# A change to a kernel

A Trainium2 kernel in raw Bass. Each change is traced through the code before it is run; then its result is given, and at the end why.

## The inputs

From the reference program:

~~~python
kernel_name = 'mk_prb_d1_jaxref_r4_a3a1dd'
~~~

The reference program's inputs, by name, type and shape:

~~~text
L0_attn_x: float32 [2, 2048, 256]
L0_attn_Wqk_t: float32 [256, 256]
L0_attn_Wv_t: float32 [256, 256]
L0_attn_Wo_t: float32 [256, 256]
L0_attn_tau_t: float32 [16, 1, 1]
L0_attn_Wqk_c: float32 [256, 256]
L0_attn_Wv_c: float32 [256, 256]
L0_attn_Wo_c: float32 [256, 256]
L0_attn_tau_c: float32 [8, 1, 1]
L0_attn_ln1_w: float32 [256]
L0_attn_ln1_b: float32 [256]
L0_attn_ln2_w: float32 [256]
L0_attn_ln2_b: float32 [256]
L0_attn_gamma1: float32 [256]
L0_attn_gamma2: float32 [256]
L0_ffn_router_W: float32 [256, 8]
L0_ffn_router_b: float32 [8]
L0_ffn_W1: float32 [8, 256, 1024]
L0_ffn_b1: float32 [8, 1024]
L0_ffn_W2: float32 [8, 1024, 256]
L0_ffn_b2: float32 [8, 256]
~~~

## The kernel

This version passes the check below. Parts that the changes do not touch are left out, as marked.

~~~python
from contextlib import ExitStack
import numpy as np
import concourse.bass as bass
from concourse import mybir
F32 = mybir.dt.float32
BF16 = mybir.dt.bfloat16
I32 = mybir.dt.int32
U32 = mybir.dt.uint32
ALU = mybir.AluOpType
ACT = mybir.ActivationFunctionType
AX = mybir.AxisListType
P = 128
EPS = 1e-5
def at_least(eng, sem, value):
    if isinstance(value, int) and value <= 0:
        return
    eng.wait_ge(sem, value)
def apart(eng):
    eng.nop(nofuse=True)
def build(nc, x, Wqk_t, Wv_t, Wo_t, tau_t, Wqk_c, Wv_c, Wo_c, tau_c, ln1_w, ln1_b, ln2_w, ln2_b,
          gamma1, gamma2, router_W, router_b, W1, b1, W2, b2, out):
    NB, S, D = x.shape
# ... lines 23 to 26 left out
    NE, _, F = W1.shape
    KC = D // P
    FC = F // P
    TOK = NB * S
    TILES = TOK // P
    TB = S // P
    GT = 4
    GROUPS = TILES // GT
# ... lines 35 to 37 left out
    SLOT_TILES = (TOK - NE) // P + NE
# ... lines 39 to 46 left out
    x_slots = nc.dram_tensor("x_slots", [SLOT_TILES * P, D], F32).ap()
    y_slots = nc.dram_tensor("y_slots", [SLOT_TILES * P, D], F32).ap()
    xn_rows = nc.dram_tensor("xn_rows", [P, TILES, D], F32).ap()
    b1_cols = nc.dram_tensor("b1_cols", [NE, P, FC], F32).ap()
    with ExitStack() as ctx:
        def sb(name, shape, dt=F32):
            return ctx.enter_context(nc.sbuf_tensor(name, shape, dt))
        def sem(name):
            return ctx.enter_context(nc.semaphore(name))
        ps = ctx.enter_context(nc.psum_tensor("ps", [P, 8, 512], F32))
        XNW = sb("XNW", [P, 3 * 2 * KC * F])
        XN = XNW[:, 0:TILES * D].rearrange("p (t d) -> p t d", t=TILES)
        XN_REST = XNW[:, TILES * D:]
# ... lines 60 to 63 left out
        YG = Vflat[:, 0:TILES * D].rearrange("p (t d) -> p t d", t=TILES)
# ... lines 65 to 83 left out
        gate = sb("gate", [P, TILES])
        pos_u = sb("pos_u", [P, TILES], U32)
        emap = sb("emap", [1, SLOT_TILES], I32)
# ... lines 87 to 96 left out
        def views(area):
            at = [0]
            def take(shape, dt=F32):
# ... lines 100 to 103 left out
                assert at[0] <= area.shape[1], at[0]
# ... lines 105 to 142 left out
        lg = take([TILES, NE])
        ex = take([TILES, NE])
        mask = take([TILES, NE])
        cnt = take([TILES, NE])
        cum = take([TILES, NE])
        s32 = take([4, TILES])
        s8 = take([6, NE])
        s8i = take([NE]).bitcast(I32)
        io_i = take([SLOT_TILES]).bitcast(I32)
        io_k = take([SLOT_TILES])
        ek = take([SLOT_TILES, NE])
        ek1 = take([SLOT_TILES])
# ... lines 155 to 157 left out
        b1T = take([NE * FC])
# ... lines 159 to 213 left out
        def fill_stack(sp, i, hh):
            r0 = i * 2 * DH + hh * DH
            for k in range(6):
                sp.dma_start(stat[k * DH:(k + 1) * DH, hh], q_parts[STAT_PARTS[k], bass.ds(r0, DH), :]
                             ).then_inc(stack_loaded[hh], 16)
                sp.dma_start(mov[k * DH:(k + 1) * DH, hh], q_parts[MOV_PARTS[k], bass.ds(r0, DH), :]
                             ).then_inc(stack_loaded[hh], 16)
            w = w_parts[:, bass.ds(i * 2 + hh, 1), :].rearrange("c h n -> (c h) n")
            sp.dma_start(stat[AUX + 3:AUX + 6, hh], w).then_inc(stack_loaded[hh], 16)
            sp.dma_start(mov[AUX:AUX + 3, hh], w).then_inc(stack_loaded[hh], 16)
        def fill_v(i, hh):
            nc.gpsimd.tensor_copy(scale[:, hh:hh + 1], tau_e[:, bass.ds(2 * i + hh, 1)]).then_inc(scale_set, 1)
            nc.gpsimd.tensor_copy(Vh[:, hh], V[:, bass.ds(2 * i + hh, 1)].rearrange("p h m d -> p (h m) d")
# ... lines 227 to 229 left out
        with nc.Block() as block:
            @block.sync
            def _(sp):
                def load_x(G, par):
                    at_least(sp, xn_ready, G - 1)
# ... lines 235 to 268 left out
                sp.dma_start(b1row[0:NE * FC], b1.rearrange("e (c p) -> (e c) p", p=P)).then_inc(turned_loaded, 16)
                with sp.Fori(1, GROUPS // 2 - 1) as it:
# ... lines 271 to 288 left out
            def _(pool):
# ... lines 290 to 298 left out
                nc.gpsimd.iota(io_i[0:1], pattern=[[1, SLOT_TILES]], base=0, channel_multiplier=0).then_inc(pool_step, 1)
# ... lines 300 to 339 left out
                def group(G, par, first=False, last=False):
# ... lines 341 to 343 left out
                    if not first:
                        back(G - 1, 1 - par)
                rstd1(0, 0)
                group(0, 0, first=True)
                group(1, 1)
                with pool.Fori(1, GROUPS // 2 - 1) as it:
# ... lines 350 to 358 left out
            def _(dve):
# ... lines 360 to 374 left out
                def make_xn(G, par):
# ... lines 376 to 379 left out
                    at_least(dve, xn_kept[par], 32 * (G // 2))
                    at_least(dve, tr_ready, 4 * (G - 1))
# ... lines 382 to 402 left out
                def back(G, par):
                    dve.wait_ge(q_taken, 2 * G + 2)
                    at_least(dve, q_split, G)
# ... lines 406 to 410 left out
                def group(G, par, first=False, last=False):
# ... lines 412 to 415 left out
                    if not first:
# ... lines 417 to 420 left out
                group(0, 0, first=True)
# ... lines 422 to 427 left out
                with dve.Fori(1, GROUPS // 2 - 1) as it:
# ... lines 429 to 433 left out
                nc.vector.tensor_tensor(lg, ps[:, 2, 0:TILES * NE].rearrange("p (t e) -> p t e", e=NE),
                                        rb.unsqueeze(1).broadcast_to([P, TILES, NE]), ALU.add).then_inc(lg_ready, 1)
# ... lines 436 to 445 left out
            def _(act):
                def group(G, par):
                    for k in range(4):
                        act.wait_ge(tr_ready, 4 * G + k + 1)
                        if k == 0:
                            at_least(act, router_done, G - 1)
                        if k == 2:
                            at_least(act, v_ready, 2 * (G - 1))
# ... lines 454 to 458 left out
                    at_least(act, parts_stored[par], PART_DMAS * 16 * (G // 2))
                    for M in range(KC):
                        act.wait_ge(q_ready, 2 * G + M + 1)
                        if M == 0:
                            at_least(act, rest_ready, G)
                            at_least(act, w_ready, G)
# ... lines 465 to 474 left out
                    at_least(act, w_split, G)
# ... lines 476 to 480 left out
                with act.Fori(1, GROUPS // 2) as it:
# ... lines 482 to 484 left out
                nc.scalar.copy(b1T, ps[:, 0, 0:NE * FC]).then_inc(b1_copied, 1)
                nc.scalar.copy(wvcT[:, :, :], ps[:, 1].rearrange("p (a b) -> p a b", a=KC))
            @block.tensor
            def _(pe):
                def turn(G, par):
                    for k in range(4):
# ... lines 491 to 495 left out
                        at_least(pe, tr_taken, 4 * G + k - 1)
# ... lines 497 to 500 left out
                def products(G, par):
# ... lines 502 to 509 left out
                    for M in range(KC):
                        at_least(pe, q_taken, 2 * (G - 1) + M + 1)
# ... lines 512 to 515 left out
                    for k in range(2):
                        at_least(pe, v_taken, 2 * (G - 1) + k + 1)
# ... lines 518 to 524 left out
                    at_least(pe, w_taken, G)
# ... lines 526 to 534 left out
                with pe.Fori(1, GROUPS // 2) as it:
# ... lines 536 to 540 left out
                nc.tensor.transpose(ps[:, 0, 0:NE * FC], b1row[0:NE * FC], ident[0:NE * FC, 0:NE * FC])
# ... lines 542 to 545 left out
                last.then_inc(b1_turned, 1)
        take_w = views(XNW[:, :])
        w1s = take_w([3, KC, F])
        w2s = take_w([3, FC, D])
        b1s = take([3, FC])
        b2s = take([3, D])
        xs = take([3, D])
        hT = take([FC, P])
        take_s = views(spare)
        xsT = take_s([3, KC, P])
# ... lines 556 to 563 stand in the diff
        tile_loaded = [sem(f"tile_loaded{k}") for k in range(3)]
        logits_ready = sem("logits_ready")
        probs_ready = sem("probs_ready")
        av_done = sem("av_done")
        o_cleared = sem("o_cleared")
        o_copied = sem("o_copied")
        rec_ready = sem("rec_ready")
        ring_ready = sem("ring_ready")
        ring_taken = sem("ring_taken")
        y_ready = sem("y_ready")
        y_taken = sem("y_taken")
# ... lines 575 to 596 stand in the diff
                    uses += [("o", 0, 0)]
                steps.append(uses)
            return steps
        def use_numbers(uses_by_step):
            table, k = {}, 0
            for uses in uses_by_step:
                for u in uses:
                    table[u] = k
                    k += 1
            return table
        def bank(i, k):
            first = 0 if isinstance(i, int) and i == 0 else 1
            return RING + (first + k) % 2
        x_again = [sem("x_again0"), sem("x_again1")]
        xn_back = sem("xn_back")
        with nc.Block() as block:
            @block.sync
            def _(sp):
# ... lines 615 to 623 stand in the diff
                    get(xs[:, tt], x_slots[bass.ds(n * P, P), :])
                    get(w1s[:, tt], W1[bass.ds(e, 1)].rearrange("e (c p) f -> p (e c) f", p=P))
                    get(b1s[:, tt], b1_cols[bass.ds(e, 1)].rearrange("e p c -> (e p) c"))
                    get(w2s[:, tt], W2[bass.ds(e, 1)].rearrange("e (c p) n -> p (e c) n", p=P))
                    get(b2s[:, tt], b2[bass.ds(e, 1), :].broadcast_to([P, D]))
                sp.wait_ge(zero_made, 1)
                sp.dma_start(x_slots.rearrange("(k p) d -> p k d", p=P),
                             zero.unsqueeze(1).broadcast_to([P, SLOT_TILES, D])).then_inc(slots_zeroed, 16)
                for dst, src in ((wo, Wo_t), (wqkc, Wqk_c), (woc, Wo_c)):
                    sp.dma_start(dst[:, :, :], src.rearrange("(c p) n -> p c n", p=P)).then_inc(late_loaded, 16)
                for dst, src in ((l2w, ln2_w), (l2b, ln2_b), (g1r, gamma1), (g2r, gamma2)):
                    sp.dma_start(dst[:, :], src.partition_broadcast(P)).then_inc(late_loaded, 16)
                for h in range(CH):
                    c, r = h // 4, h % 4
                    sp.dma_start(tauc[r * CD:(r + 1) * CD, c:c + 1],
                                 tau_c.rearrange("h a b -> h (a b)")[h:h + 1, :].broadcast_to([CD, 1])
# ... lines 640 to 667 stand in the diff
            @block.gpsimd
            def _(pool):
                def copy_v(i, hh):
# ... lines 671 to 678 stand in the diff
                pool.wait_ge(slots_zeroed, 16)
                for par in range(2):
                    pool.wait_ge(xn_kept[par], 32 * GROUPS // 2)
                for t in range(TILES):
                    if t == TILES // 2:
                        copy_v(1, 0)
# ... lines 685 to 703 stand in the diff
                    for s in range(STEPS):
                        g = STEPS * i + s
                        if route and s == 2:
                            act.wait_ge(logits_shifted, 1)
                            nc.scalar.activation(ex, lg, ACT.Exp).then_inc(logits_exp, 1)
                        if s % TB == 0:
                            act.wait_ge(scale_set, 2 * i + s // TB + 1)
                        for half in range(2):
                            act.wait_ge(logits_ready, 2 * g + half + 1)
                            if half == 0:
                                at_least(act, av_done, g - 1)
                            nc.scalar.activation(probs[:, s % 2, half * 1024:(half + 1) * 1024],
                                                 ps[:, 2 * half:2 * half + 2].rearrange("p a b -> p (a b)"),
                                                 ACT.Exp, scale=scale[:, s // TB:s // TB + 1]
                                                 ).then_inc(probs_ready, 1)
                body(0, route=True)
                with act.Fori(1, PAIRS) as i:
                    body(i)
            @block.vector
            def _(dve):
                nc.vector.memset(ps[:, AV], 0.0).then_inc(o_cleared, 1)
                def take_o(i, hh):
# ... lines 726 to 736 stand in the diff
                    nc.vector.tensor_tensor(
# ... lines 738 to 745 stand in the diff
                            take_o(i - 1, 1)
                        if s == TB:
                            take_o(i, 0)
                        for u in uses[s]:
# ... lines 750 to 767 stand in the diff
                    n[0] += 1
                    ins.then_inc(dve_route_step, 1)
                    dve.wait_ge(dve_route_step, n[0])
                def over_experts(v):
                    return v.unsqueeze(2).broadcast_to([P, TILES, NE])
                def over_tiles(v):
                    return v.unsqueeze(1).broadcast_to([P, TILES, NE])
                mx, sm, pm, idx = (s32[:, k] for k in range(4))
                dve.wait_ge(lg_ready, 1)
                mark(nc.vector.tensor_reduce(mx, lg, AX.X, ALU.max))
# ... lines 778 to 791 left out
                mark(nc.vector.tensor_copy(cnt, ps[:, Y, TILES * NE:2 * TILES * NE].rearrange("p (t e) -> p t e", e=NE)))
                for e in range(NE):
                    last = nc.vector.tensor_tensor_scan(cum[:, :, e], ones[:, 0:TILES], cnt[:, :, e], 0.0,
                                                        ALU.mult, ALU.add)
                mark(last)
                mark(nc.vector.tensor_scalar(s8[:, 1], cum[:, TILES - 1], float(P - 1), None, ALU.add))
# ... lines 798 to 805 left out
                mark(nc.vector.tensor_tensor(cum, ps[:, Y, 0:TILES * NE].rearrange("p (t e) -> p t e", e=NE), cum, ALU.add))
                mark(nc.vector.tensor_tensor(cum, cum, mask, ALU.mult))
                mark(nc.vector.tensor_reduce(mx, cum, AX.X, ALU.add))
                ends = s8[0:1, 3].unsqueeze(1).broadcast_to([1, SLOT_TILES, NE])
                mark(nc.vector.tensor_tensor(ek[0:1], io_k[0:1].unsqueeze(2).broadcast_to([1, SLOT_TILES, NE]), ends,
                                             ALU.is_ge))
                mark(nc.vector.tensor_reduce(ek1[0:1], ek[0:1], AX.X, ALU.add))
                mark(nc.vector.tensor_scalar(ek1[0:1], ek1[0:1], float(NE - 1), None, ALU.min))
                mark(nc.vector.tensor_copy(emap[:, :], ek1[0:1]))
                nc.vector.tensor_copy(pos_u[:, :], mx).then_inc(routed, 1)
                dve.wait_ge(late_loaded, 16 * N_LATE)
                mark(nc.vector.tensor_tensor(wo[:, :, :], wo[:, :, :],
# ... lines 818 to 831 stand in the diff
                    hh, m = s // TB, s % TB
                    g = STEPS * i + s
                    if m == 0:
                        pe.wait_ge(stack_loaded[hh], 16 * STACK_DMAS * (i + 1))
                    for half in range(2):
                        at_least(pe, probs_ready, 2 * g + half - 1)
                        for j in range(2):
                            q0 = (2 * half + j) * 512
                            last = nc.tensor.matmul(ps[:, 2 * half + j], stat[:, hh, m * P:(m + 1) * P],
                                                    mov[:, hh, q0:q0 + 512], start=True, stop=True)
                        last.then_inc(logits_ready, 1)
                def values(i, s):
                    hh, m = s // TB, s % TB
                    g = STEPS * i + s
                    if m == 0:
                        pe.wait_ge(v_copied, 2 * i + hh + 1)
                        at_least(pe, o_copied, 2 * i + hh)
                    pe.wait_ge(probs_ready, 2 * g + 2)
                    for j in range(NCHUNK):
                        last = nc.tensor.matmul(ps[32 * j:32 * j + VW, AV], Vh[:, hh, m],
                                                probs[:, s % 2, j * 512:(j + 1) * 512],
                                                start=(m == 0), stop=(m == TB - 1), tile_position=(0, 32 * j))
                    last.then_inc(av_done, 1)
                def turn_o(i, k, hh, shift):
                    pe.wait_ge(o_copied, 2 * (i + shift) + hh + 1)
                    for c in range(4):
# ... lines 858 to 865 stand in the diff
                            logits(i, s + 1)
                        elif not last_one:
                            logits(i + 1, 0)
                        if route and s == 10:
                            pe.wait_ge(mask_ready, 1)
                            picks, n = mask.rearrange("p t e -> p (t e)"), TILES * NE
# ... lines 872 to 901 stand in the diff
                                ins.then_inc(y_ready, 1)
# ... lines 903 to 916 stand in the diff
        AT = take([2, KC, GN])
        a2g = take([2, GT, D])
        a2T = take([KC, TOK])
        a2s = At.rearrange("p g t (c n) -> p g (t c n)", c=KC).rearrange("p g (c n) -> p g c n", c=KC)
        take_m = views(XN_REST)
        gram = take_m([NB, KC, D])
        t1 = take_m([NB, KC, D])
        rr = take_m([NB, KC, D])
        mb = take_m([NB, KC, D])
        pblk = take([NB, KC, P])
        dd = take([NB, KC, CD])
        dm = take([NB, KC, CD])
        ll = take([NB, KC, CD])
        c4 = take([NB, 3, KC])
        T_BANK, D_BANK, R_BANK, M_BANK = (6, 5), (7, 7), (4, 4), (6, 5)
        FIN = (2, 0)
        def use_a(G):
            return 0 if isinstance(G, int) and G == 0 else 4 * G - 2
        def use_a2(G):
            return 4 * G + 2 if isinstance(G, int) and G == GROUPS - 1 else 4 * G + 4
        gathered = [sem("gathered0"), sem("gathered1")]
        at_copied = sem("at_copied")
        ring3_ready = sem("ring3_ready")
        ring3_taken = sem("ring3_taken")
        wo_ready = sem("wo_ready")
        x1_ready = sem("x1_ready")
        c_step = sem("c_step")
        var3_ready = sem("var3_ready")
        rstd3_ready = sem("rstd3_ready")
        a2_ready = sem("a2_ready")
        expert_added = sem("expert_added")
        x_added = sem("x_added")
        gram_cleared = sem("gram_cleared")
        gram_done = sem("gram_done")
        gram_copied = sem("gram_copied")
        corner_turned = sem("corner_turned")
        t_ready = sem("t_ready")
        t_copied = sem("t_copied")
        dots_ready = sem("dots_ready")
# ... lines 956 to 961 stand in the diff
        r_ready = sem("r_ready")
        r_copied = sem("r_copied")
        m_ready = sem("m_ready")
        mb_ready = sem("mb_ready")
        staged = sem("staged")
        fin_ready = sem("fin_ready")
        fin_taken = sem("fin_taken")
        out_stored = sem("out_stored")
        with nc.Block() as block:
            @block.sync
            def _(sp):
                def load(G, par):
                    sp.wait_ge(x_added, G - 1)
# ... lines 975 to 978 left out
                with sp.Fori(1, GROUPS // 2) as it:
                    for par in range(2):
                        load(2 * it + par, par)
                with sp.Fori(0, GROUPS) as G:
                    store(G)
                sp.wait_ge(out_stored, 16 * GROUPS)
            @block.gpsimd
            def _(pool):
                def rstd(G, par):
# ... lines 988 to 994 stand in the diff
                for G in range(GROUPS):
                    rstd(G, G % 2)
                    for t in range(G * GT, (G + 1) * GT):
                        nc.gpsimd.indirect_dma_start(YG[:, t], None, y_slots,
                                                     bass.IndirectOffsetOnAxis(ap=pos_u[:, t:t + 1], axis=0)
                                                     ).then_inc(gathered[G % 2], 16)
                    if G > 0:
                        add_x(G - 1, (G - 1) % 2)
                add_x(GROUPS - 1, 1)
            @block.scalar
            def _(act):
                def stage_a(G, par):
                    b, t0 = G // GB, (G % GB) * GT
                    if not isinstance(G, int) or G >= 2:
                        act.wait_ge(ring3_ready, 4 * G - 8)
                    for t in range(GT):
                        last = nc.scalar.copy(
                            At[:, par, t].rearrange("p (h d) -> p h d", h=H),
                            A[:, bass.ds(b * H, H), bass.ds(t0 + t, 1)].rearrange("p h t d -> p (h t) d"))
                    last.then_inc(at_copied, 1)
                def take_at(G, par):
                    for c in range(KC):
                        act.wait_ge(ring3_ready, use_a(G) + c + 1)
                        if c == 0:
                            at_least(act, wo_ready, 2 * (G - 1))
# ... lines 1020 to 1043 left out
                def stage_f(G, par):
                    at_least(act, fin_ready, 2 * (G - 1))
# ... lines 1046 to 1050 left out
                with act.Fori(1, GROUPS // 2 - 1) as it:
# ... lines 1052 to 1057 left out
                take_gram(1)
                exp_of(0)
                take_t(1)
                take_r(0)
                stage_f(0, 0)
                stage_f(1, 1)
                exp_of(1)
                take_r(1)
                with act.Fori(1, GROUPS // 2) as it:
                    for par in range(2):
# ... lines 1068 to 1086 stand in the diff
                    for k in range(2):
                        dve.wait_ge(wo_ready, 2 * G + k + 1)
                        xv = XN[:, bass.ds(G * GT + 2 * k, 2)]
                        nc.vector.tensor_tensor(xv, ps[:, 2 + k].rearrange("p (t d) -> p t d", t=2), xv,
                                                ALU.add).then_inc(x1_ready, 1)
                    dve.wait_ge(x1_ready, 2 * G + 2)
                    apart(dve)
                    for t in range(GT):
                        last = nc.vector.bn_stats(st1[:, par, t], tile(XN, G, t))
                    last.then_inc(c_step, 1)
                    step(1)
                    for t in range(GT):
                        last = nc.vector.bn_aggr(mv1[:, par, t], st1[:, par, t])
# ... lines 1100 to 1107 stand in the diff
                        last = nc.vector.tensor_scalar(a2g[:, par, t], tile(XN, G, t), mv1[:, par, t, 0:1],
                                                       rs1[:, par, t:t + 1], ALU.subtract, ALU.mult)
                    last.then_inc(c_step, 1)
                    step(3)
                    nc.vector.tensor_tensor(a2g[:, par], a2g[:, par], l2w[:, :].unsqueeze(1).broadcast_to(rows),
                                            ALU.mult).then_inc(c_step, 1)
                    step(4)
                    nc.vector.tensor_tensor(a2g[:, par], a2g[:, par], l2b[:, :].unsqueeze(1).broadcast_to(rows),
                                            ALU.add).then_inc(a2_ready, 1)
                n = [0]
# ... lines 1118 to 1144 left out
                def probabilities(b):
                    l = ll[:, b]
                    dve.wait_ge(alg_exp, b + 1)
                    mark(nc.vector.tensor_reduce(c4[:, b, 2], l, AX.X, ALU.add))
                    mark(nc.vector.reciprocal(c4[:, b, 2], c4[:, b, 2]))
                    for r in range(P // CD):
                        q = slice(r * CD, (r + 1) * CD)
                        last = nc.vector.tensor_tensor(pblk[q, b, :, q], l[q],
                                                       c4[q, b, 2].unsqueeze(2).broadcast_to([CD, KC, CD]), ALU.mult)
                    last.then_inc(p_ready, 1)
                def fold(b):
                    dve.wait_ge(m_ready, b + 1)
                    nc.vector.tensor_tensor(mb[:, b], ps[:, M_BANK[b]].rearrange("p (c n) -> p c n", c=KC),
# ... lines 1158 to 1170 stand in the diff
                        normed(2 * it + par, par)
                normed(GROUPS - 2, 0)
# ... lines 1173 to 1185 stand in the diff
                with dve.Fori(1, GROUPS // 2) as it:
                    for par in range(2):
                        final(2 * it + par, par)
            @block.tensor
            def _(pe):
                def attn_out(G, par):
                    pe.wait_ge(at_copied, G + 1)
                    for c in range(KC):
                        at_least(pe, ring3_taken, use_a(G) + c - 1)
                        for t in range(GT):
# ... lines 1196 to 1199 left out
                    for k in range(2):
                        at_least(pe, x1_ready, 2 * (G - 1) + k + 1)
# ... lines 1202 to 1207 left out
                def gram_of(G, par):
                    b = G // GB
                    pe.wait_ge(a2_ready, G + 1)
# ... lines 1211 to 1235 left out
                def product_dots(b):
                    pe.wait_ge(t_copied, b + 1)
                    at_least(pe, alg_shifted, b)
# ... lines 1239 to 1248 left out
                def product_r(b):
                    pe.wait_ge(p_ready, b + 1)
                    at_least(pe, r_copied, b)
                    for c in range(KC):
                        last = nc.tensor.matmul(ps[:, R_BANK[b], c * D:(c + 1) * D], pblk[:, b, c], woc[:, c],
# ... lines 1254 to 1262 left out
                def finals(G, par):
                    b = G // GB
                    pe.wait_ge(staged, G + 1)
                    for k in range(2):
                        at_least(pe, fin_taken, 2 * (G - 2) + k + 1)
# ... lines 1268 to 1281 left out
                with pe.Fori(1, GROUPS // 2 - 1) as it:
# ... lines 1283 to 1303 left out
                with pe.Fori(1, GROUPS // NB // 2) as it:
# ... lines 1305 to 1307 left out
                with pe.Fori(GROUPS // NB // 2, GROUPS // 2) as it:
# ... lines 1309 to 1331 left out
~~~

## The check

Each version is built for the chip and then run in the instruction-level simulator with its race detector on. The run must end, and the outputs must be finite and agree with the reference within bounds. A version can fail by a data race, a semaphore race, a deadlock, NaN or inf, wrong values, a read of memory that it has not written, or a refusal by the build. The simulator fills memory that was never written with NaN and refuses most reads of bytes that still belong to an earlier tile.

## Change 1, to the kernel above

~~~diff
--- before.py
+++ after.py
@@ -556,8 +556,7 @@
         ysb = take_s([3, D])
         PAIRS = NB * H // 2
         STEPS = 2 * TB
-        FIRST = PAIRS - SLOT_TILES // 3
-        assert SLOT_TILES == 3 * (PAIRS - FIRST)
+        SPLIT = 3 * PAIRS - 2 - SLOT_TILES
         SUBS = 10
         TILE_DMAS = 5
         AV, Y, RING = 4, 5, 6
@@ -575,22 +574,35 @@
         y_stored = [sem(f"y_stored{k}") for k in range(3)]
         scattered = sem("scattered")
         a_ready = sem("a_ready")
-        def ring_base(i, experts):
+        def tile_number(i, tt, tiles):
+            return 2 * (i - 1) + tt if tiles == 2 else 2 * (SPLIT - 1) + 3 * (i - SPLIT) + tt
+        assert tile_number(PAIRS, 0, 3) == SLOT_TILES
+        def tiles_before(i, tt):
+            return i - 1 if tt < 2 else i - SPLIT
+        def free_at(i, tt, tiles):
+            if isinstance(i, int) and tiles_before(i, tt) == 0:
+                return 0
+            before = 2 if isinstance(i, int) and i == SPLIT else tiles
+            return tile_number(i - 1, tt, before) + 1
+        def ring_base(i, tiles):
             if isinstance(i, int) and i == 0:
                 return 0
-            if not experts:
-                return 2 * i - 1
-            return 2 * FIRST - 1 + 32 * (i - FIRST)
-        def plan(i, experts):
+            if tiles == 2:
+                return 1 + 22 * (i - 1)
+            return 1 + 22 * (SPLIT - 1) + 32 * (i - SPLIT)
+        def place(tiles, s):
+            first = 0 if tiles == 3 else STEPS - 2 * SUBS
+            tt = (s - first) // SUBS
+            return (tt, (s - first) % SUBS) if 0 <= tt < tiles else (None, None)
+        def plan(i, tiles):
             steps = []
             for s in range(STEPS):
                 uses = []
-                if experts and s < 3 * SUBS:
-                    sub = s % SUBS
-                    if sub == 0:
-                        uses += [("x", s // SUBS, 0), ("x", s // SUBS, 1)]
-                    elif sub <= FC:
-                        uses += [("h", s // SUBS, sub - 1)]
+                tt, sub = place(tiles, s)
+                if sub == 0:
+                    uses += [("x", tt, 0), ("x", tt, 1)]
+                elif tt is not None and sub <= FC:
+                    uses += [("h", tt, sub - 1)]
                 if s == 1 and not (isinstance(i, int) and i == 0):
                     uses += [("o", 1, -1)]
                 if s == TB + 1:
@@ -615,9 +627,9 @@
                 def load_stack(i, hh):
                     at_least(sp, logits_ready, 2 * (STEPS * (i - 1) + TB * (hh + 1)))
                     fill_stack(sp, i, hh)
-                def load_tile(i, tt):
-                    n = 3 * (i - FIRST) + tt
-                    at_least(sp, y_taken, n - 2)
+                def load_tile(i, tt, tiles):
+                    n = tile_number(i, tt, tiles)
+                    at_least(sp, y_taken, free_at(i, tt, tiles))
                     e = sp.value_load(emap[0:1, bass.ds(n, 1)], min_val=0, max_val=NE - 1)
                     def get(dst, src):
                         sp.dma_start(dst, src).then_inc(tile_loaded[tt], 16)
@@ -640,28 +652,33 @@
                                  ).then_inc(late_loaded, 16)
                 for par in range(2):
                     sp.wait_ge(parts_stored[par], PART_DMAS * 16 * GROUPS // 2)
-                for i in range(FIRST - 1):
-                    load_stack(i + 1, 0)
-                    load_stack(i + 1, 1)
+                load_stack(1, 0)
+                load_stack(1, 1)
                 sp.wait_ge(routed, 1)
                 sp.wait_ge(b1_stored, 16)
                 sp.wait_ge(scattered, 16 * TILES)
-                for tt in range(3):
-                    load_tile(FIRST, tt)
-                load_stack(FIRST, 0)
-                load_stack(FIRST, 1)
-                def ahead(i):
-                    load_tile(i + 1, 0)
+                load_tile(1, 0, 2)
+                load_tile(1, 1, 2)
+                with sp.Fori(1, SPLIT - 1) as i:
                     load_stack(i + 1, 0)
-                    load_tile(i + 1, 1)
-                    load_tile(i + 1, 2)
+                    load_tile(i + 1, 0, 2)
                     load_stack(i + 1, 1)
-                with sp.Fori(FIRST, PAIRS - 1) as i:
-                    ahead(i)
+                    load_tile(i + 1, 1, 2)
+                load_tile(SPLIT, 2, 3)
+                load_stack(SPLIT, 0)
+                load_tile(SPLIT, 0, 3)
+                load_stack(SPLIT, 1)
+                load_tile(SPLIT, 1, 3)
+                with sp.Fori(SPLIT, PAIRS - 1) as i:
+                    load_tile(i + 1, 0, 3)
+                    load_stack(i + 1, 0)
+                    load_tile(i + 1, 1, 3)
+                    load_tile(i + 1, 2, 3)
+                    load_stack(i + 1, 1)
                 for G in (0, 1):
                     sp.dma_start(xg[:, G], xt[:, G * GT:(G + 1) * GT, :]).then_inc(x_again[G], 16)
                 for tt, groups in ((0, (0, 1, 6, 7)), (1, (2, 3)), (2, (4, 5))):
-                    sp.wait_ge(y_taken, 3 * (PAIRS - 1 - FIRST) + tt + 1)
+                    sp.wait_ge(y_taken, tile_number(PAIRS - 1, tt, 3) + 1)
                     for G in groups:
                         at = slice(G * GT, (G + 1) * GT)
                         sp.dma_start(XN[:, at], xn_rows[:, at]).then_inc(xn_back, 16)
@@ -671,8 +688,8 @@
                     at_least(pool, av_done, STEPS * (i - 1) + TB * (hh + 1))
                     apart(pool)
                     fill_v(i, hh)
-                def store_y(i, tt):
-                    n = 3 * (i - FIRST) + tt
+                def store_y(i, tt, tiles):
+                    n = tile_number(i, tt, tiles)
                     pool.wait_ge(y_taken, n + 1)
                     pool.dma_start(y_slots[bass.ds(n * P, P), :], ysb[:, tt]).then_inc(y_stored[tt], 16)
                 pool.wait_ge(routed, 1)
@@ -685,19 +702,21 @@
                     nc.gpsimd.indirect_dma_start(x_slots, bass.IndirectOffsetOnAxis(ap=pos_u[:, t:t + 1], axis=0),
                                                  XN[:, t], None).then_inc(scattered, 16)
                 copy_v(1, 1)
-                for i in range(2, FIRST + 1):
-                    copy_v(i, 0)
-                    copy_v(i, 1)
-                with pool.Fori(FIRST, PAIRS - 1) as i:
-                    store_y(i, 0)
+                with pool.Fori(1, SPLIT) as i:
                     copy_v(i + 1, 0)
-                    store_y(i, 1)
-                    store_y(i, 2)
+                    store_y(i, 0, 2)
+                    store_y(i, 1, 2)
+                    copy_v(i + 1, 1)
+                with pool.Fori(SPLIT, PAIRS - 1) as i:
+                    store_y(i, 0, 3)
+                    copy_v(i + 1, 0)
+                    store_y(i, 1, 3)
+                    store_y(i, 2, 3)
                     copy_v(i + 1, 1)
                 for tt in range(3):
-                    store_y(PAIRS - 1, tt)
+                    store_y(PAIRS - 1, tt, 3)
                 for tt in range(3):
-                    pool.wait_ge(y_stored[tt], 16 * (PAIRS - FIRST))
+                    pool.wait_ge(y_stored[tt], 16 * tiles_before(PAIRS, tt))
             @block.scalar
             def _(act):
                 def body(i, route=False):
@@ -726,11 +745,11 @@
                     head = 2 * i + hh
                     dve.wait_ge(av_done, TB * (head + 1))
                     nc.vector.tensor_copy(osb[:, hh], ps[:, AV]).then_inc(o_copied, 1)
-                def norm(i, experts, use, hh, shift):
+                def norm(i, tiles, use, hh, shift):
                     head = 2 * (i + shift) + hh
                     k = use[("o", hh, shift)]
                     t4 = ps[:, bank(i, k)].rearrange("p (k j c) -> p j k c", k=4, j=NCHUNK)
-                    dve.wait_ge(ring_ready, ring_base(i, experts) + k + 1)
+                    dve.wait_ge(ring_ready, ring_base(i, tiles) + k + 1)
                     r = rec[:, hh].rearrange("p (j k) -> p j k", j=NCHUNK)
                     nc.vector.reciprocal(r, t4[:, :, :, DH]).then_inc(rec_ready, 1)
                     dve.wait_ge(rec_ready, head + 1)
@@ -738,8 +757,8 @@
                         A[:, bass.ds(head, 1)].rearrange("p h (j k) d -> p (h j) k d", j=NCHUNK),
                         t4[:, :, :, 0:DH], r.unsqueeze(3).broadcast_to([P, NCHUNK, 4, DH]), ALU.mult
                     ).then_inc(ring_taken, 1)
-                def body(i, experts):
-                    uses = plan(i, experts)
+                def body(i, tiles):
+                    uses = plan(i, tiles)
                     use = use_numbers(uses)
                     for s in range(STEPS):
                         if s == 0 and not (isinstance(i, int) and i == 0):
@@ -750,18 +769,18 @@
                             kind, a, b = u
                             k = use[u]
                             if kind == "o":
-                                norm(i, experts, use, a, b)
+                                norm(i, tiles, use, a, b)
                                 continue
-                            dve.wait_ge(ring_ready, ring_base(i, experts) + k + 1)
+                            dve.wait_ge(ring_ready, ring_base(i, tiles) + k + 1)
                             if kind == "x":
                                 nc.vector.tensor_copy(xsT[:, a, b], ps[:, bank(i, k), 0:P]).then_inc(ring_taken, 1)
                             else:
                                 nc.vector.tensor_scalar(hT[:, b], ps[:, bank(i, k), 0:P], b1s[:, a, b:b + 1], 0.0,
                                                         ALU.add, ALU.max).then_inc(ring_taken, 1)
-                        if experts and s < 3 * SUBS and s % SUBS == SUBS - 1:
-                            tt = s // SUBS
-                            dve.wait_ge(y_ready, 3 * (i - FIRST) + tt + 1)
-                            at_least(dve, y_stored[tt], 16 * (i - FIRST))
+                        tt, sub = place(tiles, s)
+                        if sub == SUBS - 1:
+                            dve.wait_ge(y_ready, tile_number(i, tt, tiles) + 1)
+                            at_least(dve, y_stored[tt], 16 * tiles_before(i, tt))
                             nc.vector.tensor_tensor(ysb[:, tt], ps[:, Y, 0:D], b2s[:, tt], ALU.add).then_inc(y_taken, 1)
                 n = [0]
                 def mark(ins):
@@ -818,14 +837,15 @@
                                              g1r[:, :].unsqueeze(1).broadcast_to([P, KC, D]), ALU.mult))
                 mark(nc.vector.tensor_scalar(tauc[:, :], tauc[:, :], CQ_SCALE, None, ALU.mult))
                 mark(nc.vector.tensor_reduce(diag[:, :], ident[:, :].rearrange("p (a b) -> p b a", b=CD), AX.X, ALU.add))
-                body(0, False)
-                with dve.Fori(1, FIRST) as i:
-                    body(i, False)
-                body(FIRST, True)
-                with dve.Fori(FIRST + 1, PAIRS) as i:
-                    body(i, True)
+                body(0, 0)
+                body(1, 2)
+                with dve.Fori(2, SPLIT) as i:
+                    body(i, 2)
+                body(SPLIT, 3)
+                with dve.Fori(SPLIT + 1, PAIRS) as i:
+                    body(i, 3)
                 take_o(PAIRS - 1, 1)
-                norm(PAIRS, True, {("o", 1, -1): 0}, 1, -1)
+                norm(PAIRS, 3, {("o", 1, -1): 0}, 1, -1)
             @block.tensor
             def _(pe):
                 def logits(i, s):
@@ -858,8 +878,8 @@
                         last = nc.tensor.transpose(ps[:, bank(i, k), c * P:(c + 1) * P],
                                                    osb[:, hh, c * P:(c + 1) * P], ident[:, :])
                     last.then_inc(ring_ready, 1)
-                def body(i, experts, last_one=False, route=False):
-                    uses = plan(i, experts)
+                def body(i, tiles, last_one=False, route=False):
+                    uses = plan(i, tiles)
                     use = use_numbers(uses)
                     for s in range(STEPS):
                         if s + 1 < STEPS:
@@ -872,30 +892,30 @@
                             nc.tensor.matmul(ps[:, Y, 0:n], tri, picks, start=True, stop=True)
                             nc.tensor.matmul(ps[:, Y, n:2 * n], ones[:, :], picks, start=True, stop=True
                                              ).then_inc(ranks_ready, 1)
-                        sub, tt = s % SUBS, s // SUBS
+                        tt, sub = place(tiles, s)
                         for u in uses[s]:
                             kind, a, b = u
                             k = use[u]
-                            at_least(pe, ring_taken, ring_base(i, experts) + k - 1)
+                            at_least(pe, ring_taken, ring_base(i, tiles) + k - 1)
                             if kind == "o":
                                 turn_o(i, k, a, b)
                             elif kind == "x":
                                 if b == 0:
-                                    pe.wait_ge(tile_loaded[a], 16 * TILE_DMAS * (i - FIRST + 1))
+                                    pe.wait_ge(tile_loaded[a], 16 * TILE_DMAS * (tiles_before(i, a) + 1))
                                 nc.tensor.transpose(ps[:, bank(i, k), 0:P], xs[:, a, b * P:(b + 1) * P],
                                                     ident[:, :]).then_inc(ring_ready, 1)
                             else:
                                 if b == 0:
-                                    pe.wait_ge(ring_taken, ring_base(i, experts) + use[("x", a, 1)] + 1)
+                                    pe.wait_ge(ring_taken, ring_base(i, tiles) + use[("x", a, 1)] + 1)
                                 for c in range(KC):
                                     last = nc.tensor.matmul(ps[:, bank(i, k), 0:P], w1s[:, a, c, b * P:(b + 1) * P],
                                                             xsT[:, a, c], start=(c == 0), stop=(c == KC - 1))
                                 last.then_inc(ring_ready, 1)
-                        if experts and tt < 3 and sub >= 2:
+                        if tt is not None and sub >= 2:
                             c = sub - 2
-                            pe.wait_ge(ring_taken, ring_base(i, experts) + use[("h", tt, c)] + 1)
+                            pe.wait_ge(ring_taken, ring_base(i, tiles) + use[("h", tt, c)] + 1)
                             if c == 0:
-                                at_least(pe, y_taken, 3 * (i - FIRST) + tt)
+                                at_least(pe, y_taken, tile_number(i, tt, tiles))
                             ins = nc.tensor.matmul(ps[:, Y, 0:D], hT[:, c], w2s[:, tt, c],
                                                    start=(c == 0), stop=(c == FC - 1))
                             if c == FC - 1:
@@ -903,14 +923,15 @@
                         values(i, s)
                 logits(0, 0)
                 pe.wait_ge(o_cleared, 1)
-                body(0, False, route=True)
-                with pe.Fori(1, FIRST) as i:
-                    body(i, False)
-                body(FIRST, True)
-                with pe.Fori(FIRST + 1, PAIRS - 1) as i:
-                    body(i, True)
-                body(PAIRS - 1, True, True)
-                at_least(pe, ring_taken, ring_base(PAIRS, True) - 1)
+                body(0, 0, route=True)
+                body(1, 2)
+                with pe.Fori(2, SPLIT) as i:
+                    body(i, 2)
+                body(SPLIT, 3)
+                with pe.Fori(SPLIT + 1, PAIRS - 1) as i:
+                    body(i, 3)
+                body(PAIRS - 1, 3, last_one=True)
+                at_least(pe, ring_taken, ring_base(PAIRS, 3) - 1)
                 turn_o(PAIRS, 0, 1, -1)
         take = views(work[:, :])
         At = take([2, GT, D])
@@ -956,6 +977,7 @@
         own_ready = sem("own_ready")
         norms_ready = sem("norms_ready")
         alg_step = sem("alg_step")
+        blocks_cleared = sem("blocks_cleared")
         alg_shifted = sem("alg_shifted")
         alg_exp = sem("alg_exp")
         p_ready = sem("p_ready")
@@ -988,7 +1010,7 @@
                     pool.wait_ge(var3_ready, G + 1)
                     nc.gpsimd.tensor_tensor(rs1[:, par], ve1[:, par], nhalf[:, :], ALU.pow).then_inc(rstd3_ready, 1)
                 def add_x(G, par):
-                    pool.wait_ge(expert_added, G + 1)
+                    pool.wait_ge(a2_ready, G + 1)
                     pool.wait_ge(x_again[par], 16 * (G // 2) + 16)
                     xv = XN[:, G * GT:(G + 1) * GT]
                     nc.gpsimd.tensor_tensor(xv, xv, xg[:, par], ALU.add).then_inc(x_added, 1)
@@ -1068,19 +1090,20 @@
                         stage_f(2 * it + par, par)
             @block.vector
             def _(dve):
-                nc.vector.memset(pblk, 0.0)
                 nc.vector.memset(ps[:, 4:6], 0.0).then_inc(gram_cleared, 1)
                 rows = [P, GT, D]
                 def tile(v, G, t):
                     return v[:, bass.ds(G * GT + t, 1)].rearrange("p a d -> p (a d)")
                 def add_expert(G, par):
+                    dve.wait_ge(x_added, G + 1)
                     dve.wait_ge(gathered[par], 16 * GT * (G // 2) + 16 * GT)
                     for t in range(GT):
                         last = nc.vector.scalar_tensor_tensor(tile(XN, G, t), tile(YG, G, t),
                                                               gate[:, bass.ds(G * GT + t, 1)], tile(XN, G, t),
                                                               ALU.mult, ALU.add)
                     last.then_inc(expert_added, 1)
-                def normed(G, par, first=False):
+                    dve.wait_ge(expert_added, G + 1)
+                def normed(G, par):
                     def step(n):
                         dve.wait_ge(c_step, 4 * G + n)
                         apart(dve)
@@ -1100,8 +1123,6 @@
                     last.then_inc(c_step, 1)
                     step(2)
                     nc.vector.tensor_scalar(ve1[:, par], mv1[:, par, :, 1], EPS, None, ALU.add).then_inc(var3_ready, 1)
-                    if not first:
-                        add_expert(G - 1, 1 - par)
                     dve.wait_ge(rstd3_ready, G + 1)
                     at_least(dve, gram_done, G - 1)
                     for t in range(GT):
@@ -1158,13 +1179,15 @@
                                             g2r[:, :].unsqueeze(1).broadcast_to([P, KC, D]), ALU.mult
                                             ).then_inc(mb_ready, 1)
                 def final(G, par):
+                    add_expert(G, par)
                     for k in range(2):
                         dve.wait_ge(fin_ready, 2 * G + k + 1)
                         xv = XN[:, bass.ds(G * GT + 2 * k, 2)]
                         nc.vector.tensor_tensor(xv, ps[:, FIN[par] + k].rearrange("p (t d) -> p t d", t=2), xv,
                                                 ALU.add).then_inc(fin_taken, 1)
                 dve.wait_ge(xn_back, 16 * GROUPS)
-                normed(0, 0, first=True)
+                normed(0, 0)
+                nc.vector.memset(pblk, 0.0).then_inc(blocks_cleared, 1)
                 normed(1, 1)
                 with dve.Fori(1, GROUPS // 2 - 1) as it:
                     for par in range(2):
@@ -1173,13 +1196,12 @@
                 own_dots(0)
                 normed(GROUPS - 1, 1)
                 shifted_logits(0)
-                add_expert(GROUPS - 1, 1)
+                dve.wait_ge(blocks_cleared, 1)
                 probabilities(0)
                 own_dots(1)
                 fold(0)
                 shifted_logits(1)
                 probabilities(1)
-                dve.wait_ge(x_added, GROUPS)
                 final(0, 0)
                 final(1, 1)
                 fold(1)
~~~

### Trace

1. Hunks in order.
 - `FIRST` becomes `SPLIT = 3 * PAIRS - 2 - SLOT_TILES`.
 - New helpers `tile_number`, `tiles_before`, `free_at`, `place`; `ring_base` and `plan` are rewritten (ring banks 6 and 7, `ring_ready`, `ring_taken`).
 - sync: `load_tile` and stack loads are reordered (`y_taken`, `logits_ready`, `tile_loaded[tt]`, w1s, w2s, b1s, b2s, xs); the XN reload waits change.
 - gpsimd: `store_y` and `copy_v` are reordered (ysb, `y_stored`); the final waits change.
 - vector and tensor: bodies are driven by `tiles` (Y bank 5, hT, xsT).
 - Third block: new `blocks_cleared`; `add_x` waits on `a2_ready`; the pblk memset moves; `add_expert` leaves `normed` for `final`, gains a wait on `x_added` and one on `expert_added`; the wait for `x_added` at GROUPS is removed.

2. Sizes. Two 1024-column halves give S = 2048, so TB = 16 and STEPS = 32. The old ring count of 32 per pair is 3·(2+FC)+2, so FC = 8. XN groups 0..7 give GROUPS = 8 and TILES = 32. The setup lines are left out; PAIRS = 16 and SLOT_TILES = 39 fit the old assertion and are used below. Then SPLIT = 7: pairs 1..6 take 12 tiles, pairs 7..15 take 27, total 39. `tile_number(16, 0, 3)` = 12 + 27 = 39, so the new assertion holds.

3. Ring numbering. Pair 0 has only `("o", 0, 0)`, one use. A two-tile pair has 20 + 2 = 22 uses and a three-tile pair 30 + 2 = 32. Bases: pair 1 is 1, pair 2 is 23, pair 7 is 133, pair 8 is 165, PAIRS is 421. All bases past pair 0 are odd, matching `first = 1` in `bank`. `place(2, s)` gives tile 0 at s = 12..21 and tile 1 at 22..31; for s < 12 the quotient is negative and rejected. `place(0, s)` always gives None, and `elif tt is not None` protects the comparison. Both engines use the same plan.

4. Do tile slots get overwritten early? Pair 1 loads use `free_at` = 0 after `scattered` reaches 16·TILES, so XN has been consumed. Middle, pair 4 tile 0: `free_at` is `tile_number(3, 0, 2) + 1` = 5, meaning tile 4 was taken. At SPLIT, slot 0 waits for 10 + 1 = 11 and slot 1 for 12; slot 2 is first used there and waits for nothing. Pair 15 slot 0 waits for 33 + 1 = 34. `y_taken` follows the last matmul on that slot and the b2s read, so weights and biases are free. `tile_loaded[a]` thresholds are 80·i for slots 0 and 1, and 80·(i−6) for slot 2; each slot has only one load outstanding. Closed by `at_least(sp, y_taken, free_at(i, tt, tiles))`.

5. Can sync, PE, DVE and Pool block? Pair 1 needs tile 0 at s = 12. Sync reaches it after `logits_ready` 64, which PE gives at pair 0, s = 30, and after the scatters. Pool's scatter needs `av_done` only up to 16 in its middle. In pairs 1..6 stack 0 becomes free at s = 15, tile 0 at 21, stack 1 at 30, tile 1 at 31, in the order sync waits. Pool's order is `av_done` at 15, y at 21 and 31, then `av_done` at 31. Three-tile pairs order these as 9, 15, 19, 29, 31. No cycle appears.

6. Is Y or ysb reused early? At pair 6, s = 31, DVE waits for `y_ready` 12 and `y_stored[1]` 80, which is five stores from pairs 1..5. Pair 7's first Y matmul at s = 2 waits for `y_taken` 12. hT and xsT rewrites follow a later `ring_ready`; the Trainium skill's TensorE page says matmuls complete in program order, so older reads are finished. Final stores are 15, 15 and 9 per slot, equal to `tiles_before(PAIRS, tt)`. Final `y_taken` waits are 37, 38 and 39.

7. `add_x(G)` now waits for `a2_ready` G+1. `normed(G)` reads XN in its `tensor_scalar`, passes `step(3)`, and increments `a2_ready` two operations later. Pool therefore updates XN after that read. Pool runs `rstd(G)` before `add_x(G - 1)`, so `normed(G)` is not starved. `final(G)` waits for `x_added` G+1 before DVE touches those bytes, then waits for its own `expert_added`. That replaces the removed GROUPS wait.

8. The pblk memset now follows `normed(0)`. DVE waits for `blocks_cleared` before `probabilities(0)` writes the diagonal blocks, and PE reads after `p_ready`. This access is ordered.

9. What left with the removed `add_expert(G - 1, 1 - par)`? Its wait was `gathered[par] >= 16 * GT * (G // 2) + 16 * GT`, placed in `normed` before the next steps. Formerly DVE checked `gathered[0] >= 64` for group 0 inside `normed(1)`. Pool issues group 2's gathers only after `rstd(2)`, whose `var3_ready` 3 comes from `normed(2)`, hence after that check. Same-parity groups never overlapped.

10. Now no wait on `gathered` precedes `final(0, 0)`. Is another line still holding Pool back? Its waits between gathers are `var3_ready`, `a2_ready` and `x_again`; none depends on `gathered`. DVE reaches `normed(7)` before `final(0, 0)`, and that needs `rstd3_ready` 8. Pool has by then issued the gathers of groups 0..6 unconditionally. `gathered[0]` receives 4·16 from each of groups 0, 2, 4 and 6, up to 256, while `final(0)` waits for only 64. `gathered[1]` has the same shape with groups 1, 3, 5 and 7.

11. Does queue order save it? The Trainium skill's DMA page says two DMAs through the same engine are not ordered in completion, and that two DMAs in flight sharing a semaphore let later engine completions fill an earlier count. Group 2's increments can thus help reach 64 while part of group 0's YG row has not landed. `x_added` 1 follows `add_x(0)`, which does not wait for gathers either. Nothing closes this question.

12. Consequence: `scalar_tensor_tensor` in `final(0)` may read YG while its gather is writing. The root is a wait met by different increments, present in the dependency structure on every schedule. Likely timing would leave the early gathers finished and the values right, but that gives no ordering.

13. Weighing: the tile redistribution, slot reuse and XN ordering all check out. The one fault found is the shared parity semaphore with several gather groups outstanding. The ambiguous count comes before the YG data race that depends on it, so a semaphore race is forecast at the `gathered[par]` wait.

Verdict before the run: it fails with a semaphore race (chance of passing: 10 in 100).

### Result

The version failed with a semaphore race.

~~~text
SemaphoreRace: DVE (I-7782) waits for semaphore $175 gathered0 >= 64, which can be met by Pool (I-7005) (incremented it to 16), Pool (I-7008) (incremented it to 32), Pool (I-7011) (incremented it to 48), Pool (I-7014) (incremented it to 64) and also by Pool (I-7104) (incremented it to 208), Pool (I-7107) (incremented it to 224), Pool (I-7110) (incremented it to 240), Pool (I-7113) (incremented it to 256): on hardware the wait may pass after either.
~~~

## Trying a fix

Steps 10 and 11 found this: DVE's `gathered0 >= 64` counts group 0's gathers (16 to 64), yet group 6's, raising it to 208 through 256, can also meet it. Pool must see each parity's earlier gathers complete before issuing more; that also mends `gathered1`.

~~~diff
--- before.py
+++ after.py
@@ -1017,4 +1017,5 @@
                 for G in range(GROUPS):
                     rstd(G, G % 2)
+                    at_least(pool, gathered[G % 2], 16 * GT * (G // 2))
                     for t in range(G * GT, (G + 1) * GT):
                         nc.gpsimd.indirect_dma_start(YG[:, t], None, y_slots,
~~~

Groups 2, 4 and 6 wait for 64, 128 and 192, exactly the increments already issued on `gathered[0]`; odd groups do likewise. Every later increment then follows those that DVE's wait counted. Pool waits only for its own issued gathers, so no cycle with DVE arises. The remaining risk is a fault in the moved `add_expert` or `add_x` that the race hid; the printed waits order both. Chance of passing: 88 in 100.

The patched version passed the check.

The pass confirms that the added Pool wait closes the race; the patched version was not run on a chip. It cures the fault and gives up the overlap of same-parity gathers. The cause's "Pool must see each parity's earlier gathers complete" is too strong: a semaphore for each group would also remove the ambiguity, and so would DVE waits for each parity's total before `final(0, 0)`, put in place of the partial waits. With only the partial waits kept, `gathered0 >= 64` would still have increments that it does not count and that are ordered neither after it nor after those it counts.

## Why change 1 failed

The Trainium skill's DMA page gives the rule: DMAs in flight on one semaphore can fill each other's count. Before the change, `add_expert(G - 1, 1 - par)` inside `normed` checked a group before `var3_ready` let Pool gather the next of its parity. On a chip `scalar_tensor_tensor` could read part of `YG` before it lands; likely rare in timing, and not run.

The trace in hindsight. The forecast was right. Steps 9 and 10 decided it: the removed wait had held Pool back, and 256 can accumulate against a wait for 64.

Step 5 is false in "stack 0 becomes free at s = 15". `load_stack(i + 1, 0)` waits for `logits_ready` 2·(32i + 16), reached by `logits(i, 15)`, which PE issues at s = 14. The order of events, and so the absence of a cycle, is unchanged.

Step 2 rested on left-out setup lines. The message's 256 supports GROUPS = 8 with four gathers each. The pass of the patched version settles, in the simulator, the doubts on tile slots, `free_at`, ring bases and `add_x`. The dependent `YG` race of step 12 is absent there, since Pool starts no later group of a parity until the earlier ones have landed, and DVE's count then stands for its own group.

To carry over. When a consumer's DMA wait is moved later, check whether that wait also kept the issuer from starting later DMAs on the same semaphore. If several groups can then be in flight, a partial count does not prove that its own group has landed: make the issuer wait between groups, give each group its own semaphore, or replace the partial waits by a wait for the full total.
